# A change to a kernel

A Trainium2 kernel in Tile. Each change is traced through the code before it is run; then its result is given, and at the end why.

## The inputs

From the reference program:

~~~python
kernel_name = 'mk_xattn_seq_d1_seqx_r4_28c815'
~~~

The reference program's inputs, by name, type and shape:

~~~text
x: float32 [128, 128, 256]
ctx_1024: float32 [128, 128, 256]
L0_xattn_Wq: float32 [256, 256]
L0_xattn_bq: float32 [256]
L0_xattn_Wk: float32 [256, 256]
L0_xattn_bk: float32 [256]
L0_xattn_Wv: float32 [256, 256]
L0_xattn_bv: float32 [256]
L0_xattn_Wo: float32 [256, 256]
L0_xattn_bo: float32 [256]
L0_xattn_ln1_g: float32 [256]
L0_xattn_ln1_b: float32 [256]
L0_xattn_W1: float32 [256, 1024]
L0_xattn_b1: float32 [1024]
L0_xattn_W2: float32 [1024, 256]
L0_xattn_b2: float32 [256]
L0_xattn_ln2_g: float32 [256]
L0_xattn_ln2_b: float32 [256]
~~~

## The kernel

This version passes the check below. Parts that the changes do not touch are left out, as marked.

~~~python
import collections
from contextlib import ExitStack
import concourse.bass as bass
import concourse.tile as tile
from concourse import mybir
from concourse.masks import make_identity
from concourse._compat import with_exitstack
F32 = mybir.dt.float32
AF = mybir.ActivationFunctionType
ALU = mybir.AluOpType
AX = mybir.AxisListType
P = 128
# ... lines 13 to 37 left out
):
    nc = tc.nc
    B, S, D = x.shape
    assert S == P
    DFF = W1.shape[1]
    H = 16
    DK = D // H
    KC = D // P
    FC = DFF // P
    TP = 2 * P
    NS = P // 32
    HH = H // 2
    NP = B // 2
    HP = P // 2
# ... lines 52 to 56 left out
    const = ctx.enter_context(tc.tile_pool(name="const", bufs=1))
    loads = ctx.enter_context(tc.tile_pool(name="loads", bufs=3))
    proj = ctx.enter_context(tc.tile_pool(name="proj", bufs=2))
    soft = ctx.enter_context(tc.tile_pool(name="soft", bufs=1))
    ffn = ctx.enter_context(tc.tile_pool(name="ffn", bufs=2))
    small = ctx.enter_context(tc.tile_pool(name="small", bufs=2))
    dram = ctx.enter_context(
        tc.tile_pool(name="dram", bufs=2, space=bass.MemoryType.DRAM)
    )
    psum = ctx.enter_context(tc.tile_pool(name="psum", bufs=1, space=bass.MemoryType.PSUM))
    states = {}
# ... lines 68 to 102 left out
    def row(v, name, at=None):
# ... lines 104 to 176 left out
    cxT = const.tile([P, KC, 2, P], F32, tag="cxT", name="cxT")
# ... lines 178 to 180 left out
        return psum.tile([P, 512], F32, tag=f"b{i}", name=name)
    def empty(n):
        for _ in range(n):
# ... lines 184 to 197 left out
    def transposed(src, name):
        pt = bank(name)
        for k in range(KC):
            for s in range(2):
                at = (2 * k + s) * P
# ... lines 203 to 206 left out
    def out_across(src, name, queue):
        n = src.shape[2]
        mid = dram.tile([NS, NS, 32, n], F32, tag=name[: name.index("_")], name=name)
# ... lines 210 to 217 left out
        st = states.setdefault(p, {})
# ... lines 219 to 223 left out
        st = states[p]
# ... lines 225 to 239 left out
        st = states[p]
# ... lines 241 to 250 left out
    def combine_wq():
        nc.gpsimd.tensor_tensor(dq, bqs_c[:, 1:2], bqs_c[:, 0:1], ALU.subtract)
        a = lambda m, k: wq[:, k, m * P : (m + 1) * P]
        nc.gpsimd.tensor_tensor(wqs[:, 0], a(1, 0), a(1, 1), ALU.add)
        nc.gpsimd.tensor_tensor(wqs[:, 1], wqs[:, 0], a(0, 0), ALU.subtract)
        nc.gpsimd.tensor_tensor(wqs[:, 2], a(0, 0), a(1, 0), ALU.subtract)
        nc.gpsimd.tensor_tensor(wqs[:, 3], a(0, 1), wqs[:, 1], ALU.subtract)
    def combine_x(p, part):
        st = states[p]
        blocks = st["xT"].rearrange("p k (s t) -> p (k s) t", s=2)
# ... lines 261 to 269 left out
    class Query:
        AT = {2: (0, 0), 6: (0, 1), 1: (0, 2), 4: (1, 0), 5: (1, 1), 7: (1, 2), 3: (1, 1)}
        def __init__(self, p, banks=(4, 7)):
            st = states[p]
            self.p, self.b, self.qs = p, st["xT"], st["qS"]
            self.qT = st["qT"] = proj.tile([P, KC, TP], F32, tag="qT", name=f"qT_{p}")
            self.where, self.ps = banks, {}
        def run(self, *which):
            a = lambda m, k: wq[:, k, m * P : (m + 1) * P]
            b = lambda k, s: self.b[:, k, s * P : (s + 1) * P]
            for w in which:
# ... lines 281 to 287 left out
                if u not in self.ps:
                    self.ps[u] = at_bank(self.where[u], f"pq_{self.p}_{u}")
                nc.tensor.matmul(
                    self.at(w), left, right, start=w in (2, 4), stop=True, skip_group_check=True,
                )
        def at(self, w, n=1):
            u, v = self.AT[w]
            return self.ps[u][:, v * P : (v + n) * P]
        def keep(self):
            self.u1 = self.qT[:, 1, :P]
            nc.scalar.activation(
                self.u1, self.at(1), AF.Identity, bias=bqs_c[:, 0:1], scale=1.0
            )
        def first(self):
            nc.vector.tensor_tensor(
                self.qT[:, 0].rearrange("p (s t) -> p s t", s=2),
                self.at(2, 2).rearrange("p (s t) -> p s t", s=2),
                self.u1[:, None, :].to_broadcast([P, 2, P]), ALU.add,
            )
        def u3_(self):
            self.u3 = self.qs[:, 2]
            nc.vector.scalar_tensor_tensor(
                self.u3, self.at(7), dq, self.qT[:, 0, P:], ALU.add, ALU.add
            )
        def second(self):
            nc.vector.tensor_tensor(
                self.qT[:, 1].rearrange("p (s t) -> p s t", s=2),
                self.at(4, 2).rearrange("p (s t) -> p s t", s=2),
                self.u3[:, None, :].to_broadcast([P, 2, P]), ALU.add,
            )
        def third(self):
            nc.vector.tensor_tensor(
                self.qT[:, 0, P:], self.qT[:, 0, P:], self.at(3), ALU.add
            )
    def project_keys(p):
        st = states[p]
        st["pk"] = project(wk, st["cT"], at_bank(0, f"pk_{p}") if p > 3 else bank(f"pk_{p}"))
    def copy_keys(p, ms=range(KC), es=range(2)):
        st = states[p]
# ... lines 327 to 336 left out
        st = states[p]
# ... lines 338 to 344 left out
    def spread_values(p, parts=range(2)):
        st = states[p]
        pv = st["pv"]
        st["vz"] = vzs[p % 2]
        for s in parts:
            nc.scalar.copy(
                st["vz"][:, s, :, 0:4:3, :],
                pv[:, s * D : (s + 1) * D].rearrange("p (r e d) -> p r e d", e=2, d=DK),
            )
    def stack_values(p, parts=range(2)):
        st = states[p]
        pv = st["pv"]
        st["vd"] = vds[p % 2]
        for e in parts:
            nc.scalar.copy(
                st["vd"][e * HP : (e + 1) * HP, :, :, e, :].rearrange("p s r d -> p (s r) d"),
                pv[:HP].rearrange("p (u e d) -> p u e d", e=2, d=DK)[:, :, e, :],
            )
    SOFT = {
        "sm_0": 0, "pT_0": 2, "sm_1": 3, "pT_1": 0, "sm_2": 1, "tb_2": 2, "pT_2": 3, "sm_3": 0,
        "tb_3": 1, "pT_3": 2, "sm_4": 3, "tb_4": 0, "pT_4": 3, "sm_5": 1, "tb_5": 2, "pT_5": 3,
        "sm_6": 0, "tb_6": 1, "pT_6": 0,
# ... lines 367 to 375 stand in the diff
            st["sm"] = wide(f"sm_{p}")
        at, n = (0, P) if hi else (H * P, HP)
        return st["sm"][:, at : at + H * n].rearrange("p (h j) -> p h j", j=n)
    def maxima(p, hi):
        st = states[p]
        if ("nmx", hi) not in st:
            st["nmx", hi] = small.tile([P, H], F32, tag=f"nmx{hi}", name=f"nmx{hi}_{p}")
        return st["nmx", hi]
    def scores(p, hi):
        st = states[p]
        n = P if hi else HP
        sps = [at_bank(r, f"pss{hi}_{p}_{r}") for r in range(NS)]
        for m in range(KC):
            for s in range(2):
                first = s * P
                for r in range(NS):
                    strip = slice(32 * r, 32 * r + 32)
                    nc.tensor.matmul(
                        sps[r][
                            s * HP : (s + 1) * HP, m * 2 * n : (m + 1) * 2 * n
                        ].rearrange("p (e j) -> p e j", e=2),
                        st["qT"][strip, m, first + hi * HP : first + hi * HP + HP],
# ... lines 398 to 401 left out
    def scores_both(p):
        st = states[p]
        for hi in range(2):
            st["sps", hi] = [
                at_bank(r if hi else (6, 7, 4, 5)[r], f"pss{hi}_{p}_{r}") for r in range(NS)
            ]
            one, two = (0, 1), (2, 3)
        for strips, hi, m in (
            (two, 0, 0), (one, 1, 0), (two, 0, 1), (one, 1, 1),
            (two, 1, 0), (two, 1, 1), (one, 0, 0), (one, 0, 1),
        ):
            n = P if hi else HP
            for s in range(2):
                for r in strips:
                    strip, first = slice(32 * r, 32 * r + 32), s * P
                    nc.tensor.matmul(
                        st["sps", hi][r][
                            s * HP : (s + 1) * HP, m * 2 * n : (m + 1) * 2 * n
                        ].rearrange("p (e j) -> p e j", e=2),
                        st["qT"][strip, m, first + hi * HP : first + hi * HP + HP],
# ... lines 422 to 424 left out
    def mask(p, hi, rs):
        st = states[p]
        n = P if hi else HP
        no = neg.rearrange("p u j -> p (u j)") if hi else neg[:, 1, :]
        for r in rs:
            nc.vector.tensor_tensor(
                probabilities(p, hi)[:, 4 * r : 4 * r + 4, :],
                st["sps", hi][r][:, : 4 * n].rearrange("p (n j) -> p n j", j=n),
                no[:, None, :].to_broadcast([P, 4, n]),
# ... lines 434 to 436 left out
        st = states[p]
# ... lines 438 to 440 left out
    def less(p, hi, part):
        st = states[p]
        n = P if hi else HP
        sm, nmx = probabilities(p, hi), maxima(p, hi)
        nc.gpsimd.tensor_tensor(
            sm[:, part, :], sm[:, part, :],
            nmx[:, part, None].to_broadcast([P, part.stop - part.start, n]), ALU.add,
        )
    def exponential(p, hi, part):
        sm = probabilities(p, hi)
        nc.scalar.activation(sm[:, part, :], sm[:, part, :], AF.Exp)
    ALL, ONE, TWO = slice(0, H), slice(0, HH), slice(HH, H)
    def totals(p, hi, part):
        st = states[p]
        if ("su", hi) not in st:
            st["su", hi] = small.tile([P, H], F32, tag=f"sa{hi}", name=f"sa{hi}_{p}")
        nc.vector.tensor_reduce(st["su", hi][:, part], probabilities(p, hi)[:, part, :], AX.X, ALU.add)
        reciprocal(p, hi, part)
    def sums(p, hi, part):
        st = states[p]
        sm = probabilities(p, hi)
        n = sm.shape[2]
        rs = st.pop(("rs", hi, part.start))
        nc.gpsimd.tensor_tensor(
            sm[:, part, :], sm[:, part, :],
            rs[:, :, None].to_broadcast([P, part.stop - part.start, n]), ALU.mult,
        )
    def reciprocal(p, hi, part):
        st = states[p]
        rs = small.tile([P, H], F32, tag=f"rs{hi}", name=f"rs{hi}_{p}_{part.start}")
        rs = st["rs", hi, part.start] = rs[:, part]
        nc.vector.reciprocal(rs, st["su", hi][:, part])
    def turn(p, hi, t):
        st = states[p]
        if "tb" not in st:
            st["tb"] = wide(f"tb_{p}").rearrange("p (j n) -> p j n", j=NS)
        at = (t if hi else 2) * 256
        nc.vector.transpose(
            st["tb"][:, :, at : at + 256].rearrange("p j (n a) -> p n j a", a=32),
            probabilities(p, hi).rearrange("p h j -> p (h j)")[:, t * 1024 : (t + 1) * 1024].rearrange(
                "p (n j a) -> p n j a", j=NS, a=32
            ),
        )
    def send(p, t):
        st = states[p]
        if "pT" not in st:
            pT = st["pT whole"] = wide(f"pT_{p}").rearrange("p (i n) -> p i n", i=NS)
            st["pT"] = pT.rearrange("p i (n a) -> p i n a", a=32)
        at = slice(256 * t, 256 * t + 256)
        mid = st["through", t] = dram.tile([NS, 32, NS, 256], F32, tag=f"pTt{t}", name=f"pTt{t}_{p}", bufs=1)
        nc.sync.dma_start(mid.rearrange("i b j n -> (i b) j n"), st["tb"][:, :, at])
    def fetch(p, t):
        st = states[p]
        mid = st.pop(("through", t))
        for j in range(NS):
            nc.sync.dma_start(
                st["pT whole"][32 * j : 32 * j + 32, :, 256 * t : 256 * t + 256],
                mid[:, :, j].rearrange("i b n -> b i n"),
            )
    def bring(p, queue, which):
        st = states[p]
        if "pT" not in st:
            pT = st["pT whole"] = wide(f"pT_{p}").rearrange("p (i n) -> p i n", i=NS)
            st["pT"] = pT.rearrange("p i (n a) -> p i n a", a=32)
        for u in which:
            i, j = u // NS, u % NS
            queue.dma_start(
                st["pT whole"][32 * j : 32 * j + 32, i, :], st["tb"][32 * i : 32 * i + 32, j, :]
            )
    def turned(p, hi, t):
        st = states[p]
        sm = probabilities(p, hi).rearrange("p h j -> p (h j)")
        pt = st["pt", hi, t] = bank(f"ptp{hi}_{p}_{t}")
        for i in range(4):
            at = (4 * t + i) * P
            nc.tensor.transpose(pt[:, i * P : (i + 1) * P], sm[:, at : at + P], ident)
    def untile(p, hi, t):
        st = states[p]
        if "pT" not in st:
            pT = wide(f"pT_{p}").rearrange("p (i n) -> p i n", i=NS)
            st["pT"] = pT.rearrange("p i (n a) -> p i n a", a=32)
        n = 4 * t if hi else H + 4 * t
        nc.scalar.copy(
            st["pT"][:, :, n : n + 4, :].rearrange("p i n a -> p n i a"),
            st.pop(("pt", hi, t)).rearrange("p (n i a) -> p n i a", i=NS, a=32),
        )
    def weigh(p):
        st = states[p]
        pT = st.pop("pT")
        pc = at_bank(7, f"pc_{p}") if p > 1 else bank(f"pc_{p}")
        for m in range(KC):
            for s in range(2):
                at = (m * 2 + s) * P
                for j in range(NS):
                    nc.tensor.matmul(
                        pc[32 * j : 32 * j + 32, at : at + HP],
                        st["vd"][:, s, 4 * m + j].rearrange("p e d -> p (e d)"),
                        pT[:, 2 * s : 2 * s + 2, H + 2 * j + m, :],
                        start=True, stop=True,
                    )
            for s in range(2):
                at = (m * 2 + s) * P
                for e in range(2):
                    for j in range(NS):
                        nc.tensor.matmul(
                            pc[32 * j : 32 * j + 32, at + HP : at + P],
                            st["vz"][:, s, 4 * m + j, 2 * e : 2 * e + 2, :].rearrange(
                                "p e d -> p (e d)"
                            ),
                            pT[:, 2 * s : 2 * s + 2, 4 * j + 2 * m + e, :],
# ... lines 551 to 557 stand in the diff
        st = states[p]
        po = st["po"] = at_bank(5, f"po_{p}") if p > 1 else bank(f"po_{p}")
        for s in range(2):
            for k in range(KC):
                nc.tensor.matmul(
                    po[:, s * D : (s + 1) * D], cxT[:, k, s, :], wo[:, k, :],
                    start=(k == 0), stop=(k == KC - 1),
                )
    def stats(p, t, i):
        st = states[p]
        mv = st["mv", i] = small.tile([P, 2, 2], F32, tag=f"mv{i}", name=f"mv{i}_{p}")
        for s in range(2):
            bs = small.tile([P, 6], F32, tag="bs", name=f"bs{i}_{p}_{s}", bufs=4)
            nc.vector.bn_stats(bs, t[:, s])
            nc.vector.bn_aggr(mv[:, s], bs)
    def deviation(p, i):
        st = states[p]
        ve = small.tile([P, 2, 1], F32, tag=f"ve{i}", name=f"ve{i}_{p}")
        sd = st["sd", i] = small.tile([P, 2, 1], F32, tag=f"sd{i}", name=f"sd{i}_{p}")
        nc.gpsimd.tensor_scalar(ve, st["mv", i][:, :, 1:2], LN_EPS, None, ALU.add)
        nc.gpsimd.tensor_tensor(sd, ve, power[:, :2], ALU.pow)
    def both_stats(first, second, between=None):
        tag = f"{first[0] if first else 0}_{second[0] if second else 0}"
        mv = small.tile([P, 4, 2], F32, tag="mv", name=f"mv_{tag}")
        sd = small.tile([P, 4, 1], F32, tag="sd", name=f"sd_{tag}")
        nb = small.tile([P, 4, 1], F32, tag="nb", name=f"nb_{tag}")
        bs = small.tile([P, 4, 6], F32, tag="bsb", name=f"bsb_{tag}")
        u = 0
        for ps, i, t in ((second, 2, "t2"), (first, 1, "t1")):
            for p in ps:
                for s in range(2):
                    nc.vector.bn_stats(bs[:, u + s], states[p][t][:, s])
                for v, of in (("mv", mv), ("sd", sd), ("nb", nb)):
                    states[p][v, i] = of[:, u : u + 2]
# ... lines 592 to 601 left out
    def both_shifts(mv, sd, nb):
        n = mv.shape[1]
        deviations(mv, sd, nb)
        nc.gpsimd.tensor_tensor(nb, mv[:, :, 0:1], sd, ALU.mult)
        nc.gpsimd.tensor_tensor(nb, nb, minus[:, :n], ALU.mult)
    def attention_sum(p):
        st = states[p]
        t1 = st["t1"] = ffn.tile([P, 2, D], F32, tag="t1", name=f"t1_{p}")
        nc.vector.tensor_tensor(
            t1, st.pop("po").rearrange("p (s d) -> p s d", s=2), st.pop("xb"), ALU.add
        )
    def attention_stats(p):
        stats(p, states[p]["t1"], 1)
        deviation(p, 1)
    def norm1(p, parts=range(2)):
        st = states[p]
        x1 = st["x1"] = st["t1"]
        t1, mv, sd = x1, st["mv", 1], st["sd", 1]
        for s in parts:
            if p != 1:
                nc.scalar.activation(
                    x1[:, s], t1[:, s], AF.Identity, bias=st["nb", 1][:, s], scale=sd[:, s]
                )
                continue
            nc.vector.tensor_scalar(
                x1[:, s], t1[:, s], mv[:, s, 0:1], sd[:, s], ALU.subtract, ALU.mult
            )
    def residual1(p, engine=nc.gpsimd, parts=range(2)):
        st = states[p]
        if 0 in parts:
# ... lines 632 to 635 left out
            engine.tensor_tensor(
                st["t2"], st["x1"], g1_r[:, None, :].to_broadcast([P, 2, D]), ALU.mult
            )
        if 1 in parts:
            engine.tensor_tensor(
                st["t2"], st["t2"], be1b_r[:, None, :].to_broadcast([P, 2, D]), ALU.add
            )
    def shift(p, i):
        st = states[p]
        nb = st["nb", i] = small.tile([P, 2, 1], F32, tag=f"nb{i}", name=f"nb{i}_{p}")
        for s in range(2):
            nc.gpsimd.tensor_scalar(
                nb[:, s], st["mv", i][:, s, 0:1], st["sd", i][:, s], -1.0, ALU.mult, ALU.mult
            )
    def scale_and_shift(p):
        st = states[p]
# ... lines 652 to 654 left out
        st = states[p]
# ... lines 656 to 660 left out
    def finish(p, parts=range(2)):
        t2 = states[p]["t2"]
        if 0 in parts:
            nc.gpsimd.tensor_tensor(t2, t2, g2_r[:, None, :].to_broadcast([P, 2, D]), ALU.mult)
        if 1 in parts:
            nc.gpsimd.tensor_tensor(t2, t2, be2_r[:, None, :].to_broadcast([P, 2, D]), ALU.add)
    def norm2_apart(p, at, parts=range(2)):
        st = states[p]
        t2, sd, nb = st["t2"], st["sd", 2], st["nb", 2]
        ps = once("pb", p, lambda: at_bank(at, f"pb_{p}").rearrange("p (s d) -> p s d", s=2))
# ... lines 671 to 680 left out
    def store(p):
# ... lines 682 to 697 left out
    def copy_b1():
        ps = states.pop("b1")
        for j in range(NS):
            at = slice(32 * j, 32 * j + 1)
# ... lines 702 to 720 left out
    def add_values():
        nc.scalar.copy(bov_r, states.pop("bv")[:, :D])
# ... lines 723 to 728 left out
    def block_x1(p):
        st = states[p]
        tb = st["tbx"] = ffn.tile([P, NS, 4 * 32], F32, tag="tbx", name=f"tbx_{p}", bufs=1)
        nc.vector.transpose(
            tb.rearrange("p j (u a) -> p u j a", a=32),
            st["x1"].rearrange("p s (k j a) -> p (s k) j a", k=KC, a=32),
        )
    def leave_x1(p):
        st = states[p]
        st["mid"] = out_across(st["tbx"], f"x1t_{p}", nc.sync)
    def fetch_x1(p):
        st = states[p]
        x1T = ffn.tile([P, NS, 4 * 32], F32, tag="x1T", name=f"x1T_{p}")
        back(x1T, st.pop("mid"), nc.sync)
        st["x1T"] = x1T.rearrange("p i (s k a) -> p s i k a", s=2, k=KC)
    def x1_blocks(p):
        states[p]["ptn"] = transposed(states[p]["x1"], f"ptn_{p}").rearrange(
            "p (k s i a) -> p k s i a", k=KC, s=2, i=NS
        )
    def x1_untile(p, k):
        st = states[p]
        if "x1T" not in st:
            x1T = ffn.tile([P, NS, 4 * 32], F32, tag="x1T", name=f"x1T_{p}")
# ... lines 752 to 756 left out
    def hidden(p, f, at=None):
        st = states[p]
        ph = st["ph", f] = bank(f"ph_{p}_{f}")
# ... lines 760 to 769 left out
        st = states[p]
# ... lines 771 to 777 left out
    def second(p, s, fs=range(FC), pad=0):
        st = states[p]
        if s == 0 and fs[0] == 0:
            st["py"] = at_bank(6, f"py_{p}")
        for f in fs:
# ... lines 783 to 786 left out
            for _ in range(pad):
                nc.tensor.nop(hint="pad", nofuse=True)
    def second_sum(p):
        st = states[p]
        t2 = st["t2"]
        nc.vector.tensor_tensor(t2, st.pop("py").rearrange("p (s d) -> p s d", s=2), t2, ALU.add)
    def mask_high(p, rs):
        st = states[p]
        for r in rs:
            ps = st["sps", 1][r].rearrange("p (n j) -> p n j", j=P)
            nc.vector.tensor_tensor(
                ps[:, :, HP:], ps[:, :, HP:], neg[:, 1, None, :].to_broadcast([P, 4, HP]), ALU.add
# ... lines 799 to 804 left out
    def mask_one(p, r):
        st = states[p]
        ps = st["sps", 1][r].rearrange("p (n j) -> p n j", j=P)
        nc.vector.tensor_tensor(
            ps[:, :, HP:], ps[:, :, HP:], neg[:, 1, None, :].to_broadcast([P, 4, HP]), ALU.add
        )
    def maximum_one(p, r):
        st = states[p]
# ... lines 813 to 815 left out
        )
    def low_maximum(p):
        st = states[p]
# ... lines 819 to 831 stand in the diff
        wt = const.tile([P, 4, FC // 2, P], F32, tag="wt", name="wt")
        wts.append(wt)
        w = w2.rearrange("p (k e) (h d) -> p e h k d", e=2, h=2)
# ... lines 835 to 839 left out
        st = states[p]
# ... lines 841 to 854 left out
    def once(kind, p, make):
        st = states[p]
        if kind not in st:
            st[kind] = make()
        return st[kind]
# ... lines 860 to 893 left out
    def sum_of_seven(p, part):
        st = states[p]
        t = st["t2"].rearrange("p s (h d) -> p (s h) d", h=2)
        to, of = {
# ... lines 898 to 900 left out
        of = st[of]
        if part == 3:
            of = of.rearrange("p (n d) -> p n d", d=P)
        elif part == 5:
            of = of[:, None, :].to_broadcast([P, 2, P])
        nc.vector.tensor_tensor(to, to, of, ALU.add)
# ... lines 907 to 914 left out
    def combine_normed(p, parts=(0, 2, 1, 3)):
        st = states[p]
        x1T = st["x1T"]
        if "xS" not in st:
            st["xS"] = ffn.tile([P, 4, NS, 32], F32, tag="xS", name=f"xS_{p}", bufs=1)
# ... lines 920 to 929 left out
    class Hidden:
# ... lines 931 to 943 left out
        def of(self, which):
            which = self.ONTO.get(which, which)
            if which not in self.banks:
                self.banks[which] = at_bank(self.WHERE[which], f"phs_{self.p}_{which}")
            return self.banks[which]
# ... lines 949 to 951 left out
        def product(self, which):
            raw = lambda s, k: self.st["x1T"][:, s, :, k, :]
            given = lambda k, e: lambda i: w1[:, k, (2 * i + e) * P : (2 * i + e + 1) * P]
            xs, ws = lambda i: self.st["xS"][:, i], lambda n: (lambda i: w1t[:, n, i])
# ... lines 956 to 977 left out
        def add5(self):
# ... lines 979 to 983 left out
        def add2(self):
# ... lines 985 to 993 left out
        st = states[p]
        py = st["py", s] = at_bank(6, f"py_{p}_{s}")
# ... lines 996 to 1001 left out
        st = states[p]
# ... lines 1003 to 1006 left out
    states[0] = {}
    for which, first in (("c", c_first[:, 0:2]), ("x", tokens_of[0][:, 0:2])):
        st = states[0]
# ... lines 1010 to 1062 left out
    def first_tokens(p, which):
        st = states.setdefault(p, {})
        at = slice(2 * p, 2 * p + 2)
# ... lines 1066 to 1068 left out
        st = states[p]
# ... lines 1070 to 1079 left out
    class Joint:
        def __init__(self, p):
# ... lines 1082 to 1085 left out
            self.bs = small.tile([P, 4, 6], F32, tag="bsb", name=f"bsb_{p}")
        def stats(self, i):
            of, t, u = self.parts[i]
            for s in range(2):
                nc.vector.bn_stats(self.bs[:, u + s], states[of][t][:, s])
        def aggregate(self, i):
            of, t, u = self.parts[i]
            for v in (u, u + 1):
                nc.vector.bn_aggr(self.mv[:, v], self.bs[:, v])
            for v, tile_ in (("mv", self.mv), ("sd", self.sd), ("nb", self.nb)):
                states[of][v, i] = tile_[:, u : u + 2]
# ... lines 1097 to 1115 left out
    def first_queries(p):
        if p > 7:
            return query(p).run(2, 6, 1)
        st = states[p + 1]
        st["qT"] = proj.tile([P, KC, TP], F32, tag="qT", name=f"qT_{p + 1}")
        st["pq"] = project(wq, st["xT"], at_bank(4, f"pq_{p + 1}"))
# ... lines 1122 to 1124 left out
    def step_tables():
        ops = {
# ... lines 1127 to 1131 left out
            "q3": lambda p: p > 7 and query(p).run(3),
# ... lines 1133 to 1135 left out
            "S2": lambda p: second7(p).run(2),
            "S3": lambda p: second7(p).run(3),
            "S4": lambda p: second7(p).run(4),
            "S5": lambda p: second7(p).run(5),
# ... lines 1140 to 1142 left out
            "H2": lambda p: hidden7(p).run(2),
            "H3": lambda p: hidden7(p).run(3),
            "H4": lambda p: hidden7(p).run(4),
            "H5": lambda p: hidden7(p).run(5),
            "H6": lambda p: hidden7(p).run(6),
# ... lines 1148 to 1165 left out
            "exp8": lambda p: exponential_by_head(p, 1, (8, 9), True),
            "exp10": lambda p: exponential_by_head(p, 1, (10, 11), True),
            "exp12": lambda p: exponential_by_head(p, 1, (12, 13), True),
            "exp14": lambda p: exponential_by_head(p, 1, (14, 15), True),
            "lexp0": lambda p: exponential_by_head(p, 0, (0, 1), True),
            "lexp2": lambda p: exponential_by_head(p, 0, (2, 3), True),
            "lexp4": lambda p: exponential_by_head(p, 0, (4, 5), True),
            "lexp6": lambda p: exponential_by_head(p, 0, (6, 7), True),
            "lexp8": lambda p: exponential_by_head(p, 0, (8, 9), True),
            "lexp10": lambda p: exponential_by_head(p, 0, (10, 11), True),
            "lexp12": lambda p: exponential_by_head(p, 0, (12, 13), True),
            "lexp14": lambda p: exponential_by_head(p, 0, (14, 15), True),
# ... lines 1178 to 1180 left out
            "qU3": lambda p: p > 7 and query(p).u3_(),
            "qC2": lambda p: p > 7 and query(p).second(),
            "qC12": lambda p: p > 7 and query(p).third(),
            "qs02": lambda p: p > 7 and combine_x(p + 1, 0),
            "qs1": lambda p: p > 7 and combine_x(p + 1, 1),
            "qs3": lambda p: p > 7 and combine_x(p + 1, 2),
            "k00": lambda p: copy_keys(p + 1, (0,), (0,)),
            "k01": lambda p: copy_keys(p + 1, (0,), (1,)),
            "k10": lambda p: copy_keys(p + 1, (1,), (0,)),
            "k11": lambda p: copy_keys(p + 1, (1,), (1,)),
            "vz0": lambda p: spread_values(p, (0,)),
            "vz1": lambda p: spread_values(p, (1,)),
# ... lines 1193 to 1196 left out
            "hs1": lambda p: combine_hidden(p - 4, POOL_ALONE, (1,)),
            "hs3": lambda p: combine_hidden(p - 4, POOL_ALONE, (3,)),
            "xs0": lambda p: combine_normed(p - 3, (0,)),
# ... lines 1200 to 1211 stand in the diff
            "xT": lambda p: ahead(p, "x"),
            "cT": lambda p: ahead(p, "c"),
            "t1": lambda p: attention_sum(p - 2),
            "st2": lambda p: joint(p).stats(2),
            "st1": lambda p: joint(p).stats(1),
            "ag2": lambda p: joint(p).aggregate(2),
            "ag1": lambda p: joint(p).aggregate(1),
            "shifts": lambda p: joint(p).shifts(),
            "n1a": lambda p: norm1(p - 2, (0,)),
            "n1b": lambda p: norm1(p - 2, (1,)),
            "n2a": lambda p: norm2(p - 5, (0,)),
            "n2b": lambda p: norm2(p - 5, (1,)),
            "add0": lambda p: second7(p).add(0),
            "add1": lambda p: second7(p).add(1),
            "add2": lambda p: second7(p).add(2),
            "add3": lambda p: second7(p).add(3),
            "add4": lambda p: second7(p).add(4),
            "add5": lambda p: second7(p).add(5),
            "Hkeep": lambda p: hidden7(p).keep(),
            "Hkeep2": lambda p: hidden7(p).keep2(),
            "Hu3": lambda p: hidden7(p).u3(),
            "Hadd2": lambda p: hidden7(p).add2(),
            "Hadd3": lambda p: hidden7(p).add3(),
            "Hadd4": lambda p: hidden7(p).add4(),
            "Hadd5": lambda p: hidden7(p).add5(),
# ... lines 1237 to 1240 left out
            "relu4": lambda p: hidden7(p).relu(4),
            "relu5": lambda p: hidden7(p).relu(5),
            "relu6": lambda p: hidden7(p).relu(6),
# ... lines 1244 to 1249 left out
            "store": lambda p: store(p - 5),
# ... lines 1251 to 1259 left out
        order = (
            ("load", 0), ("scores", 0), ("low2", 0), ("low3", 0), ("q261", 0), ("low0", 0), ("mask0", 0),
            ("low1", 0), ("max0", 0), ("qkeep", 0), ("relu3", 1), ("exp2", 0), ("out", 0), ("mask1", 0),
# ... lines 1263 to 1280 stand in the diff
        return ops, order
    ops, order = step_tables()
    def steps(first, last):
        for slot in range(first, last + 1):
# ... lines 1285 to 1288 left out
        st = states[NP - 1]
        py = st["last", s] = at_bank(5 + s, f"py_last_{s}")[:, :D]
# ... lines 1291 to 1295 left out
    def last_sum(s):
        st = states[NP - 1]
        if ("mv", 2) not in st:
            st["mv", 2] = small.tile([P, 2, 2], F32, tag="mv2", name="mv_last")
            st["sd", 2] = small.tile([P, 2, 1], F32, tag="sd2", name="sd_last")
        py = st["last", s]
        nc.vector.tensor_tensor(py, py, st["t2"][:, s], ALU.add)
        bs = small.tile([P, 6], F32, tag="bs", name=f"bs_last_{s}", bufs=4)
# ... lines 1304 to 1306 left out
        st = states[NP - 1]
# ... lines 1308 to 1310 left out
    def last_scale(s):
        st = states[NP - 1]
        py = st["last", s]
        nc.vector.scalar_tensor_tensor(
            py, py, st["mv", 2][:, s, 0:1], g2_r, ALU.subtract, ALU.mult
        )
    def last_shift(s):
        st = states[NP - 1]
        nc.vector.scalar_tensor_tensor(
            st["t2"][:, s], st["last", s], st["sd", 2][:, s], be2_r, ALU.mult, ALU.add
# ... lines 1321 to 1342 left out
    maximum(0, 1, ONE)
    less(0, 1, ONE)
    scores(0, 0)
    maximum(0, 1, TWO)
    mask(0, 0, (0,))
    queries(1)
    exponential(0, 1, ONE)
    values(1)
    keep_queries(1, 0)
    less(0, 1, TWO)
    exponential(0, 1, TWO)
# ... lines 1354 to 1357 left out
    maximum(0, 0, ALL)
    less(0, 0, ALL)
    totals(0, 1, ONE)
    totals(0, 1, TWO)
    sums(0, 1, ONE)
    sums(0, 1, TWO)
    spread_values(1, (0,))
    exponential(0, 0, ALL)
# ... lines 1366 to 1371 left out
    totals(0, 0, ALL)
# ... lines 1373 to 1379 left out
    maximum(1, 1, ONE)
# ... lines 1381 to 1384 left out
    sums(0, 0, ALL)
# ... lines 1386 to 1391 left out
    maximum(1, 1, TWO)
# ... lines 1393 to 1771 left out
    stats(4, states[4]["t1"], 1)
# ... lines 1773 to 1778 left out
    store(0)
# ... lines 1780 to 1795 left out
    ops["xT"](7)
    ops["qs02"](8)
    totals(6, 1, ONE)
    sums(6, 1, ONE)
# ... lines 1800 to 1809 left out
    totals(6, 1, TWO)
# ... lines 1811 to 1817 left out
    totals(6, 0, ALL)
# ... lines 1819 to 1825 left out
    ops["qs1"](8)
    sums(6, 1, TWO)
# ... lines 1828 to 1831 left out
    ops["qs3"](8)
    sums(6, 0, ALL)
# ... lines 1834 to 1852 left out
    ops["S5"](7)
# ... lines 1854 to 1865 left out
    ops["v"](7)
    ops["add1"](7)
    ops["exp8"](7)
# ... lines 1869 to 1875 stand in the diff
    ops["exp14"](7)
    ops["S2"](7)
    ops["S6"](7)
    ops["S4"](7)
# ... lines 1880 to 1885 left out
    ops["lexp12"](7)
    ops["lexp8"](7)
    ops["k00"](7)
# ... lines 1889 to 1902 stand in the diff
    ops["xs3"](7)
    ops["cT"](7)
    ops["xT"](8)
    ops["k10"](7)
    ops["vz0"](7)
    ops["vz1"](7)
    ops["k11"](7)
# ... lines 1910 to 1912 left out
    ops["Hkeep2"](7)
    ops["turn1"](7)
    ops["add4"](7)
    ops["Hu3"](7)
    ops["shifts"](7)
    ops["n1b"](7)
    ops["n1a"](7)
    ops["tbx"](7)
    ops["lexp14"](7)
    ops["H5"](7)
    ops["H2"](7)
    ops["lexp2"](7)
    ops["H4"](7)
# ... lines 1926 to 1938 stand in the diff
    ops["relu4"](7)
    ops["weigh"](8)
    ops["relu0"](7)
    ops["ctx"](8)
    ops["turn0"](7)
    ops["relu3"](7)
# ... lines 1945 to 1950 stand in the diff
    ops["out"](8)
    ops["relu5"](7)
# ... lines 1953 to 1959 stand in the diff
    ops["mask1"](8)
    ops["mask0"](8)
# ... lines 1962 to 1966 left out
    ops["exp14"](8)
    ops["S1"](8)
    ops["S2"](8)
    ops["S4"](8)
    ops["q457"](8)
    ops["exp4"](8)
    ops["add0"](8)
    ops["exp6"](8)
# ... lines 1975 to 1981 stand in the diff
    ops["lowmax"](8)
    ops["exp10"](8)
# ... lines 1984 to 1991 stand in the diff
    ops["hs0"](8)
    ops["hs1"](8)
    ops["hs2"](8)
    ops["xs0"](8)
    ops["hs3"](8)
# ... lines 1997 to 2003 stand in the diff
    ops["q3"](8)
    ops["br0"](7)
# ... lines 2006 to 2011 left out
    ops["t1"](8)
    ops["qC12"](8)
    ops["st2"](8)
    ops["cT"](8)
    ops["st1"](8)
    ops["add2"](8)
    ops["ag1"](8)
    ops["ag2"](8)
    ops["k"](8)
    ops["S5"](8)
    ops["Hkeep"](8)
    ops["H6"](8)
# ... lines 2024 to 2030 left out
    ops["lexp12"](8)
    ops["vz1"](8)
    ops["lexp2"](8)
    ops["lexp10"](8)
    ops["lexp0"](8)
# ... lines 2036 to 2042 stand in the diff
    ops["lexp4"](8)
    ops["turn1"](8)
    ops["shifts"](8)
    ops["x1g"](8)
# ... lines 2047 to 2052 stand in the diff
    ops["Hadd5"](8)
    ops["xs3"](8)
# ... lines 2055 to 2061 stand in the diff
    ops["n1b"](8)
    ops["k10"](8)
    ops["vz0"](8)
    ops["H3"](8)
    ops["Hadd3"](8)
    ops["n2b"](8)
    ops["weigh"](9)
    ops["n2a"](8)
# ... lines 2070 to 2076 stand in the diff
    ops["turn2"](8)
    ops["x1out"](8)
    ops["x1in"](8)
# ... lines 2080 to 2083 left out
    ops["relu6"](8)
    ops["relu0"](8)
    ops["relu4"](8)
# ... lines 2087 to 2092 left out
    ops["store"](59)
# ... lines 2094 to 2118 left out
    ops["qU3"](61)
    ops["qC2"](61)
    ops["v"](61)
    ops["exp2"](61)
    ops["exp0"](61)
    ops["xs1"](61)
    ops["exp8"](61)
# ... lines 2126 to 2136 stand in the diff
    ops["exp12"](61)
    ops["S2"](61)
    ops["S4"](61)
    ops["q3"](61)
    ops["st1"](61)
# ... lines 2142 to 2148 left out
    ops["ag1"](61)
    ops["shifts"](61)
    ops["k11"](61)
    ops["hs2"](61)
    ops["Hkeep"](61)
    ops["k10"](61)
    ops["lexp6"](61)
    ops["xs3"](61)
    ops["H6"](61)
# ... lines 2158 to 2162 left out
    ops["qC12"](61)
    ops["lexp2"](61)
    ops["Hkeep2"](61)
    ops["S5"](61)
    ops["H5"](61)
    ops["xT"](61)
    ops["add2"](61)
    ops["Hu3"](61)
    ops["add1"](61)
# ... lines 2172 to 2178 stand in the diff
    ops["lexp8"](61)
    ops["lexp14"](61)
    ops["lexp10"](61)
    ops["x1g"](61)
    ops["lexp0"](61)
    ops["k01"](61)
# ... lines 2185 to 2195 stand in the diff
    ops["Hadd2"](61)
    ops["Hadd3"](61)
    ops["weigh"](62)
    ops["Hadd4"](61)
    ops["relu6"](61)
    ops["relu3"](61)
# ... lines 2202 to 2214 stand in the diff
    ops["relu0"](61)
    ops["low2"](62)
    ops["relu2"](61)
    ops["relu5"](61)
# ... lines 2219 to 2221 left out
    ops["relu4"](61)
# ... lines 2223 to 2227 left out
    ops["store"](60)
    ops["x1in"](61)
    ops["xs2"](62)
# ... lines 2231 to 2238 left out
    ops["xs1"](62)
    ops["S1"](62)
    ops["mask3"](62)
    ops["low1"](62)
# ... lines 2243 to 2252 stand in the diff
    ops["qkeep"](62)
    ops["vz1"](62)
    ops["qC1"](62)
    ops["exp14"](62)
# ... lines 2257 to 2259 left out
    ops["Hkeep"](62)
    ops["S6"](62)
    ops["S2"](62)
    ops["S4"](62)
# ... lines 2264 to 2268 left out
    ops["qU3"](62)
    ops["qC2"](62)
    ops["add3"](62)
    ops["H6"](62)
    ops["lexp12"](62)
    ops["q3"](62)
# ... lines 2275 to 2281 stand in the diff
    ops["S5"](62)
    ops["t1"](62)
    ops["br4"](61)
    ops["S7"](62)
    ops["br8"](61)
    ops["br12"](61)
# ... lines 2288 to 2300 stand in the diff
    ops["br0"](61)
# ... lines 2302 to 2319 stand in the diff
    ops["k00"](62)
    ops["n1b"](62)
    ops["k11"](62)
# ... lines 2323 to 2325 left out
    ops["H4"](62)
# ... lines 2327 to 2332 left out
    ops["turn2"](62)
    ops["br0"](62)
    ops["store"](61)
# ... lines 2336 to 2338 left out
    ops["n2b"](62)
# ... lines 2340 to 2342 left out
    ops["relu6"](62)
    add_bo(62)
    ops["relu4"](62)
    ops["relu2"](62)
    ops["relu5"](62)
# ... lines 2348 to 2384 left out
    w59.add(1)
    h60.run(6)
    exponential_by_head(63, 1, (6, 7), True)
# ... lines 2388 to 2394 stand in the diff
    residual1(60, nc.gpsimd, (0,))
    exponential_by_head(63, 1, (12, 13), True)
    h60.keep()
    h60.run(5)
    low_maximum(63)
    h60.u2()
    h60.run(7)
    norm1(61, (1,))
# ... lines 2403 to 2409 stand in the diff
    exponential_by_head(63, 0, (8, 9), True)
    exponential_by_head(63, 0, (0, 1), True)
    exponential_by_head(63, 0, (10, 11), True)
    exponential_by_head(63, 0, (4, 5), True)
    exponential_by_head(63, 0, (6, 7), True)
# ... lines 2415 to 2423 stand in the diff
    combine_normed(60, (3,))
    h60.u3()
# ... lines 2426 to 2443 stand in the diff
    turn(63, 0, 0)
    combine_normed(61, (2,))
# ... lines 2446 to 2482 left out
    ops["store"](62)
    combine_hidden(60, POOL_ALONE, (0,))
    combine_hidden(60, POOL_ALONE, (1,))
    h61.add2()
# ... lines 2487 to 2502 left out
    h61.add5()
# ... lines 2504 to 2552 left out
    h62.add2()
    residual1(62, nc.gpsimd, (0,))
    h62.add5()
# ... lines 2556 to 2699 left out
~~~

## The check

Each version is built for the chip and then run in the instruction-level simulator with its race detector on. The run must end, and the outputs must be finite and agree with the reference within bounds. A version can fail by a data race, a semaphore race, a deadlock, NaN or inf, wrong values, a read of memory that it has not written, or a refusal by the build. The simulator fills memory that was never written with NaN and refuses most reads of bytes that still belong to an earlier tile. Tile gives a tile its slot at its first write; tiles of one tag take their slots in the order in which the code first writes them, while other ready work may be reordered; a deadlock over slots is found when the kernel is built.

## Change 1, to the kernel above

~~~diff
--- before.py
+++ after.py
@@ -367,9 +367,15 @@
     }
     def wide(name):
         kind, p = name.split("_")
-        turn_ = 3 * (int(p) - 7) + ("sm", "tb", "pT").index(kind)
-        at = SOFT[name] if name in SOFT else (2, 3, 1, 0)[turn_ % 4]
+        at = SOFT[name] if name in SOFT else {"sm": 2, "tb": 1, "pT": 0}[kind]
         return soft.tile([P, NS * (H + HH) * 32], F32, tag=f"wide{at}", name=name)
+    spare = {}
+    def aside(at, n):
+        if not spare:
+            spare[0] = soft.tile([P, NS * (H + HH) * 32], F32, tag="wide3", name="aside")
+        return spare[0][:, at : at + n]
+    def weight_sums(p):
+        return aside(2048 + 32 * (p % 2), 32)
     def probabilities(p, hi):
         st = states[p]
         if "sm" not in st:
@@ -551,7 +557,29 @@
                             start=(e == 0), stop=(e == 1),
                         )
         st["pc"] = pc
+    def divide(p):
+        ws = aside(2112, 32)
+        nc.vector.reciprocal(ws, weight_sums(p))
+        nc.vector.transpose(aside(2144 + 32 * (p % 2), 32), ws)
+    def send_divisors(p):
+        mid = states[p]["divisors"] = dram.tile([32, NS, 32], F32, tag="rt", name=f"rt_{p}")
+        nc.sync.dma_start(
+            mid.rearrange("c b t -> b c t"), aside(2144 + 32 * (p % 2), 32)
+        )
+    def fetch_divisors(p):
+        mid = states[p].pop("divisors").rearrange("(k w) b t -> k (w b t)", w=4)
+        nc.sync.dma_start(
+            aside(512 * (p % 2), 512), mid[:, None, :].to_broadcast([HH, DK, 512])
+        )
     def context(p):
+        if p > 6:
+            pc = states[p].pop("pc").rearrange("p (m s i) -> p m s i", m=KC, s=2)
+            by = aside(512 * (p % 2), 512).rearrange("p (m l s t) -> p m l s t", m=KC, l=2, s=2)
+            for l, at in ((0, slice(1, HP)), (1, slice(HP, P))):
+                nc.vector.tensor_tensor(
+                    cxT[:, :, :, at], pc[:, :, :, at], by[:, :, l, :, at.start - l * HP :], ALU.mult
+                )
+            return
         pc = states[p].pop("pc").rearrange("p (u i) -> p u i", i=P)
         nc.scalar.copy(cxT.rearrange("p m s i -> p (m s) i")[:, :, 1:], pc[:, :, 1:])
     def attention_out(p):
@@ -819,13 +847,13 @@
         nc.vector.tensor_reduce(maxima(p, 0), probabilities(p, 0), AX.X, ALU.max, negate=True)
     def exponential_by_head(p, hi, heads, summed=False):
         st = states[p]
-        if summed and ("su", hi) not in st:
-            st["su", hi] = small.tile([P, H], F32, tag=f"sa{hi}", name=f"sa{hi}_{p}")
         sm, nmx = probabilities(p, hi), maxima(p, hi)
         for h in heads:
             src = st["sps", 1][h // 4][:, h % 4 * P : h % 4 * P + P] if hi else sm[:, h, :]
+            u = 8 * (h // 4) + 4 * (h % 2) + 2 * (h % 4 // 2) + hi
+            of = lambda h: weight_sums(p)[:, u : u + 1]
             nc.scalar.activation(sm[:, h, :], src, AF.Exp, bias=nmx[:, h : h + 1], scale=1.0, **(
-                {"accum_out": st["su", hi][:, h : h + 1]} if summed else {}
+                {"accum_out": of(h)} if summed else {}
             ))
     wts = []
     def combine_w2():
@@ -1200,12 +1228,9 @@
             "xs2": lambda p: combine_normed(p - 3, (2,)),
             "xs1": lambda p: combine_normed(p - 3, (1,)),
             "xs3": lambda p: combine_normed(p - 3, (3,)),
-            "rcp1": lambda p: reciprocal(p, 1, ONE),
-            "rcp2": lambda p: reciprocal(p, 1, TWO),
-            "rcp0": lambda p: reciprocal(p, 0, ALL),
-            "sum1": lambda p: (sums(p, 1, ONE), p == 7 and combine_wq()),
-            "sum2": lambda p: sums(p, 1, TWO),
-            "sum0": lambda p: sums(p, 0, ALL),
+            "rcp": lambda p: divide(p),
+            "rout": lambda p: send_divisors(p),
+            "rin": lambda p: fetch_divisors(p),
             "turn0": lambda p: turn(p, 1, 0),
             "turn1": lambda p: turn(p, 1, 1),
             "turn2": lambda p: turn(p, 0, 0),
@@ -1263,18 +1288,18 @@
             ("max1", 0), ("q457", 0), ("hs2", 0), ("S1", 0), ("exp0", 0), ("k", 0), ("exp6", 0), ("exp4", 0),
             ("x1b", 1), ("hs0", 0), ("fin2", 2), ("hs1", 0), ("hs3", 0), ("xs0", 0), ("mask2", 0),
             ("mask3", 0), ("max2", 0), ("add0", 0), ("lowmax", 0), ("qC1", 0), ("exp10", 0), ("max3", 0),
-            ("qU3", 0), ("t1", 0), ("exp8", 0), ("rcp1", 0), ("lexp0", 0), ("xT", 0), ("exp14", 0),
+            ("qU3", 0), ("t1", 0), ("exp8", 0), ("lexp0", 0), ("xT", 0), ("exp14", 0),
             ("exp12", 0), ("lexp6", 0), ("v", 0), ("vd1", 0), ("H1", 0), ("lexp4", 0), ("S6", 0),
-            ("lexp2", 0), ("Hkeep", 0), ("k01", 0), ("lexp12", 0), ("vz1", 0), ("rcp2", 0), ("S2", 0),
-            ("qC2", 0), ("st1", 0), ("ag1", 0), ("q3", 0), ("S4", 0), ("add2", 0), ("qC12", 0), ("sum2", 0),
-            ("S5", 0), ("store", 2), ("xs1", 0), ("sum1", 0), ("H6", 0), ("xs2", 0), ("xs3", 0),
+            ("lexp2", 0), ("Hkeep", 0), ("k01", 0), ("lexp12", 0), ("vz1", 0), ("S2", 0),
+            ("qC2", 0), ("st1", 0), ("ag1", 0), ("q3", 0), ("S4", 0), ("add2", 0), ("qC12", 0),
+            ("S5", 0), ("store", 2), ("xs1", 0), ("H6", 0), ("xs2", 0), ("xs3", 0),
             ("turn1", 0), ("add1", 0), ("S3", 0), ("add3", 0), ("S7", 0), ("st2", 0), ("H7", 0), ("ag2", 0),
             ("H5", 0), ("turn0", 0), ("add4", 0), ("cT", 0), ("shifts", 0), ("k00", 0), ("lexp10", 0),
-            ("lexp14", 0), ("lexp8", 0), ("Hkeep2", 0), ("n1a", 0), ("n1b", 0), ("k11", 0), ("n2b", 0),
-            ("rcp0", 0), ("add5", 0), ("Hu3", 0), ("H2", 0), ("Hadd5", 0), ("H4", 0), ("Hadd2", 0),
+            ("lexp14", 0), ("lexp8", 0), ("rcp", 0), ("rout", 0), ("rin", 0), ("Hkeep2", 0), ("n1a", 0), ("n1b", 0), ("k11", 0), ("n2b", 0),
+             ("add5", 0), ("Hu3", 0), ("H2", 0), ("Hadd5", 0), ("H4", 0), ("Hadd2", 0),
             ("Hadd4", 0), ("H3", 0), ("tbx", 0), ("Hadd3", 0), ("weigh", -1), ("k10", 0), ("vd0", 0),
             ("relu2", 0), ("n2a", 0), ("vz0", 0), ("relu1", 0), ("ctx", -1), ("relu0", 0), ("relu7", 0),
-            ("relu6", 0), ("relu4", 0), ("relu5", 0), ("qs02", -1), ("qs1", -1), ("qs3", -1), ("sum0", 0),
+            ("relu6", 0), ("relu4", 0), ("relu5", 0), ("qs02", -1), ("qs1", -1), ("qs3", -1),
             ("bo", 0), ("turn2", 0), ("fin1", 0), ("x1g", 0), ("x1out", 0), ("br0", 0), ("x1in", 0),
             ("br12", 0), ("br4", 0), ("br8", 0),
         )
@@ -1869,7 +1894,6 @@
     ops["hs3"](7)
     ops["exp10"](7)
     turn(6, 1, 1)
-    ops["rcp1"](7)
     ops["H1"](7)
     ops["ag2"](7)
     ops["add0"](7)
@@ -1889,14 +1913,12 @@
     ops["Hkeep"](7)
     ops["t1"](7)
     ops["xs0"](7)
-    ops["rcp2"](7)
     ops["st1"](7)
     ops["add2"](7)
     ops["xs1"](7)
     ops["ag1"](7)
     ops["add3"](7)
     ops["xs2"](7)
-    ops["sum2"](7)
     ops["S7"](7)
     ops["H6"](7)
     ops["add5"](7)
@@ -1926,13 +1948,15 @@
     ops["Hadd5"](7)
     ops["lexp0"](7)
     ops["lexp6"](7)
+    ops["rcp"](7)
+    ops["rout"](7)
+    ops["rin"](7)
     ops["Hadd2"](7)
     ops["k01"](7)
-    ops["sum1"](7)
+    combine_wq()
     ops["vd1"](7)
     ops["vd0"](7)
     ops["H3"](7)
-    ops["rcp0"](7)
     ops["Hadd4"](7)
     ops["Hadd3"](7)
     ops["relu6"](7)
@@ -1945,6 +1969,7 @@
     ops["relu2"](7)
     ops["relu1"](7)
     ops["scores"](8)
+    ops["turn2"](7)
     ops["low2"](8)
     ops["q261"](8)
     ops["low3"](8)
@@ -1953,7 +1978,6 @@
     ops["relu7"](7)
     ops["x1g"](7)
     ops["x1b"](7)
-    ops["sum0"](7)
     ops["mask3"](8)
     ops["max3"](8)
     ops["low0"](8)
@@ -1975,7 +1999,6 @@
     ops["max0"](8)
     ops["exp2"](8)
     ops["max2"](8)
-    ops["turn2"](7)
     ops["exp0"](8)
     ops["qC1"](8)
     ops["exp8"](8)
@@ -1984,8 +2007,6 @@
     ops["v"](8)
     ops["qU3"](8)
     ops["qC2"](8)
-    ops["rcp1"](8)
-    ops["rcp2"](8)
     ops["x1out"](7)
     ops["x1in"](7)
     ops["load"](8)
@@ -1997,7 +2018,6 @@
     ops["xs2"](8)
     ops["xs1"](8)
     ops["S6"](8)
-    ops["sum1"](8)
     ops["bo"](8)
     ops["H1"](8)
     store(1)
@@ -2036,7 +2056,6 @@
     ops["k11"](8)
     ops["add5"](8)
     ops["Hkeep2"](8)
-    ops["sum2"](8)
     ops["n2b"](7)
     ops["lexp8"](8)
     ops["vd1"](8)
@@ -2047,6 +2066,9 @@
     ops["n1a"](8)
     ops["Hu3"](8)
     ops["lexp14"](8)
+    ops["rcp"](8)
+    ops["rout"](8)
+    ops["rin"](8)
     ops["H4"](8)
     ops["add4"](8)
     ops["H2"](8)
@@ -2055,7 +2077,6 @@
     ops["qs02"](9)
     ops["Hadd4"](8)
     ops["qs1"](9)
-    ops["rcp0"](8)
     ops["Hadd2"](8)
     ops["k00"](8)
     ops["k01"](8)
@@ -2070,7 +2091,6 @@
     ops["tbx"](8)
     ops["relu5"](8)
     ops["ctx"](9)
-    ops["sum0"](8)
     ops["qs3"](9)
     ops["fin1"](7)
     ops["fin1"](8)
@@ -2126,11 +2146,9 @@
     ops["t1"](61)
     ops["k"](61)
     ops["exp10"](61)
-    ops["rcp1"](61)
     ops["xs2"](61)
     ops["H1"](61)
     ops["add0"](61)
-    ops["sum1"](61)
     ops["exp14"](61)
     ops["cT"](61)
     ops["fin2"](60)
@@ -2172,7 +2190,6 @@
     ops["Hadd5"](61)
     ops["S3"](61)
     ops["add4"](61)
-    ops["rcp2"](61)
     ops["vz1"](61)
     ops["S7"](61)
     ops["H2"](61)
@@ -2185,11 +2202,13 @@
     ops["lexp12"](61)
     ops["n1a"](61)
     ops["H3"](61)
-    ops["sum2"](61)
     ops["add5"](61)
     ops["n1b"](61)
     ops["n2a"](61)
     ops["lexp4"](61)
+    ops["rcp"](61)
+    ops["rout"](61)
+    ops["rin"](61)
     ops["vd0"](61)
     ops["H4"](61)
     ops["st2"](62)
@@ -2202,13 +2221,13 @@
     ops["ctx"](62)
     ops["relu1"](61)
     ops["tbx"](61)
-    ops["rcp0"](61)
     ops["ag2"](62)
     ops["qs02"](62)
     ops["qs1"](62)
     ops["qs3"](62)
-    ops["sum0"](61)
     ops["x1b"](61)
+    ops["turn1"](61)
+    ops["turn2"](61)
     ops["scores"](62)
     ops["low3"](62)
     ops["out"](62)
@@ -2243,10 +2262,8 @@
     ops["v"](62)
     ops["max3"](62)
     ops["exp8"](62)
-    ops["turn2"](61)
     ops["mask0"](62)
     ops["add0"](62)
-    ops["turn1"](61)
     ops["exp10"](62)
     ops["exp12"](62)
     ops["n2b"](61)
@@ -2275,7 +2292,6 @@
     ops["lexp0"](62)
     ops["H7"](62)
     ops["lexp10"](62)
-    ops["rcp1"](62)
     ops["add2"](62)
     ops["qC12"](62)
     ops["lexp4"](62)
@@ -2288,13 +2304,11 @@
     ops["Hkeep2"](62)
     ops["st1"](62)
     ops["lexp2"](62)
-    ops["sum1"](62)
     ops["H5"](62)
     ops["ag1"](62)
     ops["vd0"](62)
     ops["add1"](62)
     ops["shifts"](62)
-    ops["rcp2"](62)
     ops["Hu3"](62)
     ops["add5"](62)
     ops["lexp6"](62)
@@ -2302,18 +2316,18 @@
     ops["lexp8"](62)
     ops["S3"](62)
     ops["lexp14"](62)
+    ops["rcp"](62)
+    ops["rout"](62)
+    ops["rin"](62)
     ops["k"](62)
     ops["k01"](62)
     ops["n1a"](62)
     ops["vd1"](62)
     ops["turn0"](62)
-    ops["sum2"](62)
     ops["Hadd5"](62)
     ops["xs3"](62)
-    ops["rcp0"](62)
     ops["fin2"](61)
     ops["add4"](62)
-    ops["sum0"](62)
     ops["turn1"](62)
     ops["H2"](62)
     ops["Hadd2"](62)
@@ -2388,7 +2402,6 @@
     exponential_by_head(63, 1, (0, 1), True)
     maximum_one(63, 3)
     exponential_by_head(63, 1, (14, 15), True)
-    reciprocal(63, 1, ONE)
     h60.run(4)
     both_shifts(*j61)
     w59.run(3)
@@ -2403,7 +2416,6 @@
     norm1(61, (0,))
     w59.add(2)
     w59.run(7)
-    reciprocal(63, 1, TWO)
     ops["br12"](62)
     ops["br8"](62)
     ops["br4"](62)
@@ -2415,9 +2427,11 @@
     exponential_by_head(63, 0, (12, 13), True)
     exponential_by_head(63, 0, (14, 15), True)
     exponential_by_head(63, 0, (2, 3), True)
+    divide(63)
+    send_divisors(63)
+    fetch_divisors(63)
     w59.add(4)
     block_x1(61)
-    sums(63, 1, TWO)
     w59.add(3)
     h60.run(2)
     weigh(62)
@@ -2426,18 +2440,15 @@
     turn(63, 1, 1)
     h60.add5()
     h60.add4()
-    sums(63, 1, ONE)
     w59.add(5)
     h60.add2()
     ops["fin1"](62)
     context(62)
     h60.run(3)
-    reciprocal(63, 0, ALL)
     leave_x1(61)
     send(63, 1)
     fetch_x1(61)
     values(63)
-    sums(63, 0, ALL)
     attention_out(62)
     turn(63, 1, 0)
     h60.add3()
~~~

### Trace

1. Hunks in order.
- `wide`: for p ≥ 7 the tag becomes sm→wide2, tb→wide1, pT→wide0. `aside` is one tile on tag wide3, `weight_sums` lives in it.
- `divide`, `send_divisors`, `fetch_divisors`: new; aside columns, DRAM tag "rt".
- `context`: for p > 6, a VectorE multiply of PSUM pc by aside columns into cxT.
- `exponential_by_head`: accum_out moves to aside.
- ops tables and order: rcp1/2/0 and sum1/2/0 go; rcp, rout, rin come.
- Explicit slots 7, 8, 61, 62 and the tail: the same exchange; `combine_wq()` is called directly; turn2(7), turn1(61), turn2(61) move earlier.

2. Size of aside. The tile has 4·24·32 = 3072 columns. By-blocks are 0..511 and 512..1023; sums are 2048..2079 and 2080..2111; ws is 2112..2143; the transposed blocks are 2144..2175 and 2176..2207. Nothing overlaps, and 2208 < 3072. The tag already had this shape, so no space is added.

3. Is wide3 free when aside is first written? Earlier wide3 users are sm_1, pT_2, sm_4, pT_4, pT_5. The last, pT_5, is read by weigh(5). The first aside write is the first exp of p=7. The naming gives `ops["weigh"](8)` in slot 7, just before `ops["scores"](8)`, which fits weigh(6); weigh(5) is then at the end of slot 6, in lines left out. No later `wide` call yields 3, because for p ≥ 7 the dict holds only 2, 1, 0. The printed lines show no conflict.

4. sm_7 → sm_8, now both wide2. Readers of sm_7 include turn1(7), turn0(7), turn2(7). The first two stand before weigh(8). `ops["turn2"](7)` is now after `ops["scores"](8)`, which writes PSUM only, and before `ops["low2"](8)`, the earliest possible sm_8 writer. For sm_8 → sm_9, `ops["turn2"](8)` is in slot 8. In the steady order, turn2 is near the end and low2 near the start of the next slot.

5. sm_61 → sm_62: turn1(61) and turn2(61) are now before `ops["scores"](62)`, ahead of low3(62). turn0(61) is in lines left out. turn0..2(62) are all printed before the slot-63 section.

6. tb on wide1. tb_6 must be read by its brings before turn1(7). From turn1(7) to weigh(8) every line is printed and none is a bring of 6, so they come earlier. For tb_7, br0(7) precedes turn1(8); its sisters are left out. For tb_61, br4, br8, br12, br0(61) precede turn0(62) and turn1(62). For tb_62, br0, br12, br8, br4(62) precede turn(63,1,1). In the steady order the four brings end the slot.

7. pT on wide0. br0(7) comes after weigh(6) in slot 7. br(61) comes after `ops["weigh"](62)`, which reads pT_60. `weigh(62)` precedes the tail's use of pT_63. Must weigh(61) precede br0(62)? Yes, since pT_61 and pT_62 now share a slot; its line is left out, with a six-line gap after H4(62) and just before turn2(62) and br0(62). In the steady order weigh follows H4, Hadd4, H3. The printed lines do not contradict that order.

8. Are all 32 sum columns written before `divide`? u = 8(h//4) + 4(h%2) + 2((h%4)//2) + hi. h=0, hi=0 gives 0; h=6, hi=1 gives 8+0+2+1 = 11; h=15, hi=1 gives 24+4+2+1 = 31. It is one-to-one. In the order table, lexp0, 6, 4, 2, 12, 10, 14, 8 all precede rcp. Slots 61, 62 and 63 print all eight low pairs ahead of it. Slot 7 prints six, and slot 8 seven, the others being left out; no lexp lies between the new rcp and the old rcp0 position in either slot.

9. Mapping. The 32×32 block transpose gives out[32b+c, t] = ws[32b+t, c]. `send_divisors` puts it in mid[c, b, t]. `fetch_divisors` reads c = 4k+w, so k = 2j+e and w = 2m+hi, repeated over 16 partitions. In `weigh`, partition 32j+16e+d is 16k+d, and hi head tile 4j+2m+e has h//4=j, (h%4)//2=m, h%2=e: agreement. The free index w·128 + 32b + t is m·256 + hi·128 + s·64 + t', which `(m l s t)` splits with t=64.

10. Low heads: tile H+2j+m holds two 64-wide heads e=0,1, stacked by vd; the output partition is again 32j+16e+d. l=0 covers positions 1..63 with by from 1; l=1 covers 64..127 with by from 64−64 = 0. Operands are [128,2,2,63] and [128,2,2,64]. Column 0 of cxT is skipped, as the old copy skipped it.

11. Legality of `context`: one PSUM tensor input and one SBUF input on VectorE. The Trainium skill's limit of at most one PSUM tensor input per VectorE instruction is kept. cxT is SBUF.

12. DMA shapes. `mid.rearrange("c b t -> b c t")` is [4,32,32] against an SBUF [128,32]; the fetch is [8,16,512] against [128,512]. Element counts are 4096 and 65536 on each side, and flat order agrees: b·32+c and k·16+d are the partitions. The SBUF side steps partitions in dim 0 only. Would the builder demand equal ranks? The Trainium skill does not say, so this stays an unclosed risk. Repeating a source is permitted by the skill's DMA rules; the destination names each element once.

13. Ordering. accum_out → reciprocal → transpose → DMA out → DMA in → multiply all go through tiles, so Tile sets the waits, including that between the two DMAs through mid. Rewriting the p%2 halves two pairs later follows context(p) in code: ctx for p runs in slot p+1, rin for p+2 in slot p+2.

14. Pairs up to 6: context keeps the copy, and totals(6), sums(6) remain. context(7) in slot 8 follows rin(7) in slot 7. `combine_wq()` keeps its old place, before any p > 7 query.

15. Unnormalised turns: turn1(7), turn0(7) follow their exps. Row maxima are subtracted, so each weight is at most 1 and sums are at most 128; dividing after the linear product gives the same result. Row 0's divisor is never used.

16. Removed names: each printed explicit call of rcp0..2 and sum0..2 for 7, 8, 61, 62 is deleted, as are the tail's calls for 63. No popped "rs" remains for p ≥ 7.

17. Weighing: no fault is shown. The riskiest access is sm_8 taking sm_7's slot, closed by `ops["turn2"](7)` standing before `ops["low2"](8)`. The residual risks are the unseen place of weigh(61) (deadlock) and the DMA ranks (refusal). The forecast is a pass.

Verdict before the run: it passes the check (chance of passing: 75 in 100).

### Result

The version passed the check.

## Why change 1 passed

A near version deadlocked:

~~~text
DeadlockException: Deadlock detected!
Tile sm_8_2390 (needed by I-2391, InstTensorTensor from kernel.py::436) is waiting for a slot of tag 'wide2' of pool 'soft' (bufs=1); all of that tag's slots are held by sm_7_2068.
Tile pq_9_0_2393 (needed by I-2394, InstMatmult from kernel.py::290) is waiting for a slot of tag 'b4' of pool 'psum' (bufs=1); all of that tag's slots are held by pss0_8_2_2352.
If the tiles on a line above must be live at the same time, raise bufs= for their tag or give some of them another tag.
  line 2706, in kernel: with _tile.TileContext(nc) as tc:
~~~

From that version to this one:

~~~diff
--- before.py
+++ after.py
@@ -1970,4 +1970,5 @@
     ops["relu1"](7)
     ops["scores"](8)
+    ops["turn2"](7)
     ops["low2"](8)
     ops["q261"](8)
@@ -1999,5 +2000,4 @@
     ops["exp2"](8)
     ops["max2"](8)
-    ops["turn2"](7)
     ops["exp0"](8)
     ops["qC1"](8)
@@ -2227,4 +2227,6 @@
     ops["qs3"](62)
     ops["x1b"](61)
+    ops["turn1"](61)
+    ops["turn2"](61)
     ops["scores"](62)
     ops["low3"](62)
@@ -2261,8 +2263,6 @@
     ops["max3"](62)
     ops["exp8"](62)
-    ops["turn2"](61)
     ops["mask0"](62)
     ops["add0"](62)
-    ops["turn1"](61)
     ops["exp10"](62)
     ops["exp12"](62)
~~~

The weakest point is sm_8 taking sm_7's slot. After the change `{"sm": 2, "tb": 1, "pT": 0}[kind]` puts every sm from p = 7 on tag wide2, in `soft` with bufs=1. The old rotation gave sm_7 wide2 and sm_8 wide0, which let the passing kernel keep `ops["turn2"](7)` far behind `ops["low2"](8)`.

This version moves turn2(7), the last reader of sm_7, to between `ops["scores"](8)` and `ops["low2"](8)`.

The near version left it after `ops["max2"](8)`. Its message says sm_8's first TensorTensor waits for wide2, held by sm_7. The same mask must read pss0_8_2, which `(6, 7, 4, 5)[r]` puts in b4, so pq_9_0 waits for b4 too. What stops turn2(7) from going ahead is not in the message; likely it stays queued behind the blocked work in code order.

turn1(61) and turn2(61) are moved before `ops["scores"](62)` for the same reason; leaving only these late was not run.

Rule, from the message and the code: with bufs=1, on an engine that issues its instructions in code order, the earlier tile's last access on that engine must stand before the next tile's first write there. The near version was found at build time, so nothing reached a chip.

The trace in hindsight. Step 4 decided it, with step 5 doing the same for 61 and 62; step 17 ranked the same access first. One statement in step 4 is false: `ops["turn0"](7)` stands after `ops["weigh"](8)`, not before it. It still precedes `ops["scores"](8)` and `ops["low2"](8)`, so the step's conclusion holds. Recounted: 4·24·32 = 3072, last used column 2207; slot 7 prints six low pairs and slot 8 seven; 4096 and 65536 elements in the two DMAs.

Steps 3, 5, 6, 7 and 8 rested partly on left-out lines: weigh(5), turn0(61), some brings, weigh(61) and three low pairs. Step 8 counted only low pairs, not the high ones. The pass settles, for the build and the simulator, the DMA ranks of step 12 and the slot order around weigh(61); it settles nothing about the chip.

To carry over. When a change puts successive tiles on one tag with bufs=1 in place of rotating tags, check for each pair that every reader of the old tile stands in the code before the first write of the new one, including the hand-ordered slots.
